# A change to a kernel

A Trainium2 kernel in raw Bass. Each change is traced through the code before it is run; then its result is given, and at the end why.

## The inputs

From the reference program:

~~~python
kernel_name = 'mk_xattn_ffn_d2_seqx_r8_c143a3'
~~~

The reference program's inputs, by name, type and shape:

~~~text
x: float32 [2, 256, 128]
ctx_1024: float32 [2, 512, 128]
mask_BxS2_bf1: bool [2, 512]
L0_xattn_Wq: float32 [128, 128]
L0_xattn_Wk: float32 [128, 128]
L0_xattn_Wv: float32 [128, 128]
L0_xattn_Wo: float32 [128, 128]
L0_xattn_bo: float32 [128]
L0_ffn_W_router: float32 [128, 8]
L0_ffn_b_router: float32 [8]
L0_ffn_W1: float32 [8, 128, 512]
L0_ffn_b1: float32 [8, 512]
L0_ffn_W2: float32 [8, 512, 128]
L0_ffn_b2: float32 [8, 128]
L1_xattn_cos: float32 [512, 32]
L1_xattn_sin: float32 [512, 32]
L1_xattn_ln_lat_g: float32 [128]
L1_xattn_ln_lat_b: float32 [128]
L1_xattn_ln_ctx_g: float32 [128]
L1_xattn_ln_ctx_b: float32 [128]
L1_xattn_Wq: float32 [128, 1024]
L1_xattn_Wkv: float32 [128, 2048]
L1_xattn_Wo: float32 [1024, 128]
L1_xattn_bo: float32 [128]
L1_ffn_weight: float32 [128, 128]
L1_ffn_bias: float32 [128]
~~~

## The kernel

This version passes the check below. Parts that the changes do not touch are left out, as marked.

~~~python
import math
from contextlib import ExitStack
import numpy as np
import concourse.bass as bass
from concourse import mybir
P = 128
B, S, S2, D = 2, 256, 512, 128
T, C = B * S, B * S2
TT, CT = T // P, C // P
QT, KT = S // P, S2 // P
H = 16
DK0 = D // H
DK1 = 64
HALF = DK1 // 2
PAIRS = H // 2
G = H // 4
# ... lines 17 to 25 stand in the diff
RING = 8
RING1 = 8
# ... lines 28 to 34 stand in the diff
    ALU, ACT, AX = mybir.AluOpType, mybir.ActivationFunctionType, mybir.AxisListType
    ctx = ExitStack()
    with ctx:
        def sb(name, shape, dt=f32):
            return ctx.enter_context(nc.sbuf_tensor(name, shape, dt))
        def sem(name):
            return ctx.enter_context(nc.semaphore(name))
        k_scr = nc.dram_tensor("k_scr", (B, DK0, NPART, H, S2), bf16, kind="Internal").ap()
        q_scr = nc.dram_tensor("q_scr", (B, NPART, P, S), bf16, kind="Internal").ap()
        m_scr = nc.dram_tensor("m_scr", (NPART, C), bf16, kind="Internal").ap()
        reg_k = sb("reg_k", [P, 8192])
        Ks = reg_k[:, :].bitcast(bf16).rearrange("p (b h t) -> p b h t", b=B, h=H)
        kst = reg_k[:, :].rearrange("p (b a t) -> p b a t", b=B, a=PAIRS)
        reg_q = sb("reg_q", [P, 4096])
        Qs = reg_q[:, :].bitcast(bf16).rearrange("p (b h t) -> p b h t", b=B, h=H)
# ... lines 50 to 54 left out
        qz = reg_p[:, 0:512].rearrange("p (t d) -> p t d", t=TT)
        qzb = reg_p[:, 512:768].bitcast(bf16).rearrange("p (t d) -> p t d", t=TT)
        qzT = reg_p[:, 768:1024].bitcast(bf16)
# ... lines 58 to 60 left out
        res = reg_z[:, 1536:2048]
        res2 = res[:, 0:S]
        kparts = reg_z[:, 2048:2048 + 768].bitcast(bf16).rearrange("p (j t) -> p j t", j=NPART)
        qparts = reg_z[:, 2816:2816 + 384].bitcast(bf16).rearrange("p (j t) -> p j t", j=NPART)
        kparts1 = reg_z[:, 3200:3200 + 768].bitcast(bf16).rearrange("p (j t) -> p j t", j=NPART)
        reg_y = sb("reg_y", [P, 384])
        qparts1 = reg_y[:, :].bitcast(bf16).rearrange("p (j t) -> p j t", j=NPART)
# ... lines 68 to 73 left out
        wv1 = reg_p[:, 7168:8192]
        v1 = sb("v1", [P, CT, H * DK1])
        v0 = sb("v0", [P, CT, H, DK0 + 1])
        ctx_tok = sb("ctx_tok", [P, CT, D])
        wq1 = ctx_tok[:, :, :].rearrange("p c d -> p (c d)")
        ctxT = sb("ctxT", [P, C])
        x = sb("x", [P, TT, D])
        xb = sb("xb", [P, TT, D])
        xb_flat = xb[:, :, :].rearrange("p t d -> p (t d)")
        y = sb("y", [P, TT, D])
        yT = sb("yT", [P, T])
        l0w = sb("l0w", [P, 4, D])
# ... lines 86 to 90 left out
        mask16 = sb("mask16", [16, C // 16], u8)
        mval = sb("mval", [16, 2, C // 16])
        mpart = sb("mpart", [16, NPART, C // 16], bf16)
        b2 = sb("b2", [E, D])
        small = sb("small", [P, 4 * D + 2 * E + E * FT + 4])
# ... lines 96 to 98 left out
        lncol = small[:, 3 * D + 2 * E + E * FT:3 * D + 2 * E + E * FT + 4]
        wf = small[:, 3 * D + 2 * E + E * FT + 4:4 * D + 2 * E + E * FT + 4]
        ident = sb("ident", [P, P])
        identb = sb("identb", [P, P], bf16)
# ... lines 103 to 105 left out
        onesb = sb("onesb", [NPART, S2], bf16)
        done_col = sb("done_col", [P, 1])
        warm = sb("warm", [P, 1])
        st = sb("st", [P, CT + TT, 6])
        mv = sb("mv", [P, CT + TT, 2])
        ve = sb("ve", [P, CT + TT])
# ... lines 112 to 119 stand in the diff
        wT = rs1[0:E, :, :].rearrange("p r q -> p (r q)")
        oT0 = yT
        gt = sb("gt", [P, QT, E, E])
# ... lines 123 to 128 left out
        qw = sb("qw", [P, 2, D], bf16)
        sc = sb("sc", [P, 8])
        st2 = [ctx.enter_context(nc.psum_tensor(f"st{i}", [P, 1024], f32)) for i in range(2)]
        b4, b5, b6, b7 = (ctx.enter_context(nc.psum_tensor(f"b{i}", [P, 512], f32)) for i in (4, 5, 6, 7))
        bank = [st2[0][:, 0:512], st2[0][:, 512:1024], st2[1][:, 0:512], st2[1][:, 512:1024],
                b4[:, :], b5[:, :], b6[:, :], b7[:, :]]
        in_x, in_w0, in_ctxT0, in_ctxT1, in_mask, in_maskb, in_ctx, in_wv, in_rope, in_wk, in_small, in_w1, in_w2, \
# ... lines 136 to 142 stand in the diff
        dve_step = sem("dve_step")
        normed = sem("normed")
        tr = sem("tr")
        k0_ps, q0_ps, v0_ps = sem("k0_ps"), sem("q0_ps"), sem("v0_ps")
        q0_f, v0_sb = sem("q0_f"), sem("v0_sb")
        kf_sb, parts, parts1 = sem("kf_sb"), sem("parts"), sem("parts1")
        mparts = sem("mparts")
        scr_k, scr_q = [sem(f"scr_k{b}") for b in range(B)], [sem(f"scr_q{b}") for b in range(B)]
        scr_m, mask_rows = sem("scr_m"), sem("mask_rows")
        stack = [[sem("stack0_0"), sem("stack0_1")], [sem("stack1")]]
        ctx_shift, ctx_normed = sem("ctx_shift"), sem("ctx_normed")
        ctxn = sem("ctxn")
# ... lines 155 to 162 stand in the diff
        yT_sb = sem("yT_sb")
        rt_lg, rt_ex, rt_w = sem("rt_lg"), sem("rt_ex"), sem("rt_w")
        h_ps, h_sb, y_ps, y_acc = sem("h_ps"), sem("h_sb"), sem("y_ps"), sem("y_acc")
        rot_m, rkey_sb = sem("rot_m"), sem("rkey_sb")
        kst_out = [[sem(f"kst{b}_out{i}") for i in range(2)] for b in range(B)]
        xbias, x_new = sem("xbias"), sem("x_new")
        q1_ps, q1_sb = sem("q1_ps"), sem("q1_sb")
# ... lines 170 to 175 stand in the diff
        maxima = [("mx", q, i) for q in range(QG) for i in range(4 * QT)]
# ... lines 177 to 186 stand in the diff
        tail = [[("t1", b * QT), ("t1", b * QT + 1), ("t2", b), ("wo", b), ("yt", b), ("rt", b), ("wt", b), ("b2", b)]
                for b in range(B)]
# ... lines 189 to 195 stand in the diff
            if u > 4 and u % 4 == 3:
                order.append(("pv", u // 4 - 1, 3))
            if u in tail_at:
# ... lines 199 to 203 left out
        for n in range(B * E):
# ... lines 205 to 215 left out
            if E - 1 <= n < E + 2:
                order.append(("ln1", 0, n - E + 1))
            if n == E + 2:
                order.append(("l1t", 0))
# ... lines 220 to 228 stand in the diff
            if g == 1:
                order.append(("ln1", 1, 1))
            if g == G + 1:
# ... lines 232 to 241 left out
        last = GROUPS - 1
        order += [("w1p", 0, 0, 4), ("o1", last, 0), ("os", last), ("rec", last), ("o1", last, 1), ("w1p", 1, 0, 4), ("w1p", 0, 4, 6),
                  ("w1p", 1, 4, 6), ("nrm", last), ("w1o", 1)]
# ... lines 245 to 251 stand in the diff
        def hidden(n, f):
            return bank[6 + f // 2][:, f % 2 * S:(f % 2 + 1) * S] if n >= B * E - 2 else bank[f][:, 0:S]
        def rotated(n):
# ... lines 255 to 258 left out
        def _(sp):
            def load(dst, src, s):
                sp.dma_start(dst, src).then_inc(s, 16)
            load(x[:, :, :], a["x"], in_x)
            load(ctx_tok[:, :, :], a["ctx"], in_ctx)
# ... lines 264 to 311 stand in the diff
            for i in range(G):
                b, a0 = i // (G // 2), 4 * (i % (G // 2))
                sp.wait_ge(rkey_sb, 2 * (2 * i + 2))
                for half in range(2):
                    for j in range(4):
                        r = j % 2 * DK1 + half * HALF
                        sp.dma_start(kst[r:r + HALF, b, a0 + j // 2:a0 + j // 2 + 3:2, :],
                                     shipped(i, half)[HALF * j:HALF * (j + 1), :, :]).then_inc(kst_out[b][i % 2], 16)
# ... lines 320 to 328 stand in the diff
            def link(ins):
                steps[0] += 1
                ins.then_inc(pool_step, 1)
                pool.wait_ge(pool_step, steps[0])
            nc.gpsimd.memset(onesb[:, :], 1.0).then_inc(ones_set, 1)
# ... lines 334 to 337 left out
            link(nc.gpsimd.affine_select(out=ident[:, :], in_=ident[:, :], compare_op=ALU.not_equal, fill=1.0,
                                         base=0, pattern=[[-1, P]], channel_multiplier=1))
            link(nc.gpsimd.tensor_copy(identb[:, :], ident[:, :]))
# ... lines 341 to 346 stand in the diff
                pool.wait_ge(stats, powers[0])
# ... lines 348 to 353 stand in the diff
            link(nc.gpsimd.tensor_tensor(mval[:, 1, :], mval[:, 0, :], mpart[:, 0, :], ALU.subtract))
            link(nc.gpsimd.tensor_copy(mpart[:, 1, :], mval[:, 1, :]))
# ... lines 356 to 362 stand in the diff
                ins.then_inc(parts1, 1)
                pool.wait_ge(parts1, done_parts[0])
            pool.wait_ge(kf_sb, 2)
# ... lines 366 to 373 left out
            part(nc.gpsimd.tensor_tensor(qparts1[:, 2, :], xb_flat[:, 0:S], qparts1[:, 1, :], ALU.subtract))
            pool.wait_ge(in_small, 16 * 2)
            nc.gpsimd.tensor_tensor(xb[:, :, :], x[:, :, :], bias0[:, None, :].broadcast_to([P, TT, D]),
# ... lines 377 to 389 stand in the diff
                    if i < 2:
                        power(QT)
                    if i != 1:
                        continue
                    pool.wait_ge(x_new, B + b + 1)
                    nc.gpsimd.tensor_tensor(xb[:, b * QT:(b + 1) * QT, :], x[:, b * QT:(b + 1) * QT, :],
                                            bias1[:, None, :].broadcast_to([P, QT, D]), ALU.add).then_inc(xbias, 1)
                elif kind == "kp":
                    n = item[1]
                    pool.wait_ge(rot_m, n + 1)
                    for half, op in ((0, ALU.subtract), (1, ALU.add)):
                        src = rot[:, n % G, half, :, :]
                        nc.gpsimd.tensor_tensor(rotated(n)[:, half, :], src[:, 0, :], src[:, 1, :], op).then_inc(rkey_sb, 1)
# ... lines 403 to 454 stand in the diff
                    values(item[1])
                elif kind == "st":
                    u = item[1]
# ... lines 458 to 462 left out
                    elif u == 11:
                        load(w2[:, :, :, :], a["w2"], in_w2)
                    elif u == 16:
                        load(wk1[:, :, :], a["wk1"].rearrange("p (n c) -> p n c", n=2 * G), in_wk)
# ... lines 467 to 472 stand in the diff
                    if g == 0:
                        act.wait_ge(stack[1][0], 16 * 2 * NPART)
                    nc.scalar.activation(o0[:, g, :], bank[6][:, 0:S], ACT.Copy).then_inc(o0_sb, 1)
# ... lines 476 to 480 left out
                elif kind == "hid":
                    n = item[1]
                    for f in range(FT):
# ... lines 484 to 486 left out
                        nc.scalar.activation(hT[:, n % 2, f, :], hidden(n, f), ACT.Relu,
                                             bias=b1[:, n % E, f:f + 1]).then_inc(h_sb, 1)
                elif kind == "l1t":
                    b = item[1]
                    act.wait_ge(misc_ps, misc[item])
                    nc.scalar.activation(yT[:, b * S:(b + 1) * S], bank[7][:, 0:S], ACT.Identity,
                                         scale=lncol[:, 0:1], bias=lncol[:, 1:2]).then_inc(misc_done, 1)
                elif kind == "q1":
# ... lines 495 to 498 left out
                    nc.scalar.activation(qp[:, g % 2, :, :], bank[7 if g == 1 else 6].rearrange("p (a q) -> p a q", a=2),
                                         ACT.Copy).then_inc(q1_sb, 1)
                elif kind == "s1":
# ... lines 502 to 504 left out
                    for u in (2 * n, 2 * n + 1):
# ... lines 506 to 509 left out
                        nc.scalar.activation(prob[:, u % RING1, :], st2[u % 2][:, :], ACT.Exp,
                                             scale=DK1 ** -0.5).then_inc(st_exp, 1)
        @block.vector
        def _(dve):
            steps = [0]
            def link(ins):
                steps[0] += 1
                ins.then_inc(dve_step, 1)
                dve.wait_ge(dve_step, steps[0])
            norms = [0]
            def norm_stats(src, first, tiles):
# ... lines 521 to 526 left out
                nc.vector.tensor_scalar_add(ve[:, CT:CT + tiles], mv[:, CT:CT + tiles, 1], EPS).then_inc(stats, 1)
# ... lines 528 to 538 left out
            def part(ins):
                done_parts[0] += 1
                ins.then_inc(parts, 1)
# ... lines 542 to 547 stand in the diff
            for c in range(CT):
                last = nc.vector.bn_stats(st[:, c, :], ctx_tok[:, c, :])
            link(last)
# ... lines 551 to 554 left out
            nc.vector.tensor_scalar_add(ve[:, 0:CT], mv[:, 0:CT, 1], EPS).then_inc(stats, 1)
            norms[0] += 1
            dve.wait_ge(in_maskb, 16)
            dve.wait_ge(k0_ps, 1)
            nc.vector.tensor_tensor(kf[:, 0:S2], bank[4], maskb[:, 0:S2], ALU.mult).then_inc(kf_sb, 1)
# ... lines 560 to 570 stand in the diff
            link(nc.vector.tensor_copy(qparts[:, 1, :], res2))
            part(nc.vector.tensor_tensor(qparts[:, 2, :], res2, qparts[:, 1, :], ALU.subtract))
            dve.wait_ge(k0_ps, 2)
            nc.vector.tensor_tensor(kf[:, S2:2 * S2], bank[5], maskb[:, S2:2 * S2], ALU.mult).then_inc(kf_sb, 1)
            nc.vector.memset(bank[6], 0.0).then_inc(o0_sb, 1)
            mx = 0
            for item in order:
                kind = item[0]
                if kind == "mx":
                    _, q, i = item
                    mx += 1
# ... lines 582 to 598 stand in the diff
                    o = bank[7].rearrange("p (h c) -> p h c", h=H)
                    link(nc.vector.reciprocal(rs0[:, t, :], o[:, :, DK0]))
                    nc.vector.tensor_tensor(on0[:, t, :, :], o[:, :, 0:DK0],
                                            rs0[:, t, :, None].broadcast_to([P, H, DK0]), ALU.mult).then_inc(misc_done, 1)
                elif kind == "t2":
                    b = item[1]
                    take(item)
                    nc.vector.tensor_copy(oT0[:, b * S:(b + 1) * S], bank[7][:, 0:S]).then_inc(misc_done, 1)
                elif kind in ("wo", "w1o"):
                    b = item[1]
                    dve.wait_ge(xbias, 1 if kind == "wo" else 1 + B)
# ... lines 610 to 612 left out
                    if item == ("w1o", 1):
# ... lines 614 to 616 left out
                        last.then_inc(misc_done, 1)
                    else:
                        nc.vector.tensor_tensor(x[:, b * QT:(b + 1) * QT, :],
                                                bank[7][:, 0:S].rearrange("p (t d) -> p t d", t=QT),
                                                xb[:, b * QT:(b + 1) * QT, :], ALU.add).then_inc(misc_done, 1)
                    dve.wait_ge(misc_done, misc[item])
                    nc.vector.tensor_copy(done_col[:, :], x[:, b * QT, 0:1]).then_inc(x_new, 1)
# ... lines 624 to 627 left out
                    if kind == "w1o":
                        dve.wait_ge(normed, norm[item])
                        nc.vector.tensor_reduce(sc[:, 3 * b:3 * b + 1], y[:, b * QT:(b + 1) * QT, :], AX.XY, ALU.max,
                                                apply_absolute_value=True).then_inc(sc_sb, 1)
                elif kind == "yt":
                    b = item[1]
                    take(item)
                    nc.vector.tensor_copy(yT[:, b * S:(b + 1) * S], bank[7][:, 0:S]).then_inc(misc_done, 1)
# ... lines 636 to 698 left out
                elif kind == "ln1":
                    _, b, i = item
# ... lines 701 to 706 left out
                elif kind == "s1":
                    n = item[1]
                    for u in (2 * n, 2 * n + 1):
# ... lines 710 to 719 left out
                        nc.vector.tensor_tensor(hsum[:, u % RING1, :], prob[:, u % RING1, 0:2 * S],
                                                prob[:, u % RING1, 2 * S:4 * S], ALU.add).then_inc(summed, 1)
                elif kind == "rec":
                    g = item[1]
                    dve.wait_ge(s1_ps, g + 1)
                    nc.vector.reciprocal(rs1[:, g % 2, :], bank[7][:, 0:S]).then_inc(rs_sb, 1)
                elif kind == "nrm":
# ... lines 727 to 729 left out
                    nc.vector.tensor_tensor(oT1[:, g // G, 2 * (g % G):2 * (g % G) + 2, :],
                                            bank[4 + g % 2].rearrange("p (a q) -> p a q", a=2),
                                            rs1[:, g % 2, None, :].broadcast_to([P, 2, S]), ALU.mult).then_inc(o1_sb, 1)
                    if g == 1:
                        nc.vector.tensor_reduce(sc[:, 1:2], wf[:, :], AX.X, ALU.add,
                                                apply_absolute_value=True).then_inc(sc_sb, 1)
                elif kind == "lnf":
                    norm_apply(y, x, 0, QT)
                    dve.wait_ge(normed, norm[("w1o", 0)])
                    nc.vector.tensor_reduce(sc[:, 0:1], y[:, 0:QT, :], AX.XY, ALU.max,
                                            apply_absolute_value=True).then_inc(sc_sb, 1)
# ... lines 741 to 743 left out
                    link(nc.vector.scalar_tensor_tensor(out=qw[:, 0, :], in0=wf[:, :], scalar=sc[:, 4:5],
                                                        in1=qw[:, 1, :], op0=ALU.is_gt, op1=ALU.subtract))
            dve.wait_ge(sc_ps, 1)
# ... lines 747 to 761 stand in the diff
                return nc.tensor.matmul(o, l, r, start=start, stop=stop)
            def transposes(src, first, tiles, dst):
                for t in range(tiles):
                    last = nc.tensor.transpose(dst[:, t * P:(t + 1) * P], src[:, first + t, :], ident[:, :])
                return last
            def values(n):
# ... lines 768 to 775 stand in the diff
                if misc[item] > 1:
                    pe.wait_ge(misc_done, misc[item] - 1)
            pe.wait_ge(in_w0, 16)
            pe.wait_ge(in_ctxT0, 16)
            mm(bank[4], l0w[:, 1, :], ctxT[:, 0:S2]).then_inc(k0_ps, 1)
# ... lines 781 to 800 stand in the diff
            sums_out, misc_out = 0, 0
            for item in order:
                kind = item[0]
# ... lines 804 to 808 left out
                elif kind == "mx":
                    _, q, i = item
                    b, h, t = q // G, 4 * (q % G) + i // QT, i % QT
# ... lines 812 to 836 stand in the diff
                        pe.wait_ge(st_exp, u - 1)
                    for k in range(KT):
                        last = mm(st2[u % 2][:, k * S:(k + 1) * S], Ks[0:ALL_ROWS, b, h, k * P:(k + 1) * P], Qs[0:ALL_ROWS, b, h, :])
                    last.then_inc(st_ps, 1)
                elif kind == "pv":
                    _, g, k = item
                    b = g // G
                    if k == 0:
                        pe.wait_ge(st_exp, 4 * g + 4)
                        pe.wait_ge(o0_sb, g + 1)
                    for j in range(4):
                        u = 4 * g + j
                        last = mm(bank[6][32 * j:32 * j + DK0 + 1, 0:S], v0[:, b * KT + k, u % H, :],
                                  prob[:, u % RING, k * S:(k + 1) * S], start=(k == 0), stop=(k == KT - 1))
                    if k == KT - 1:
                        last.then_inc(pv0, 1)
                elif kind == "t1":
                    t = item[1]
                    b, half = t // QT, t % QT
# ... lines 856 to 859 left out
                    last.then_inc(misc_ps, 1)
                elif kind == "t2":
# ... lines 862 to 865 left out
                    last.then_inc(misc_ps, 1)
                elif kind == "wo":
# ... lines 868 to 870 left out
                    last.then_inc(misc_ps, 1)
                elif kind in ("yt", "l1t"):
                    b = item[1]
                    pe.wait_ge(normed, norm[("wo", b) if kind == "yt" else ("ln1", b, 2)])
                    if sums_out:
                        pe.wait_ge(rs_sb, sums_out)
                    transposes(y, b * QT, QT, bank[7]).then_inc(misc_ps, 1)
                elif kind == "rt":
                    b = item[1]
                    pe.wait_ge(in_small, 16 * 2)
                    for t in range(QT):
                        last = mm(bank[7][:, t * E:(t + 1) * E], yT[:, (b * QT + t) * P:(b * QT + t + 1) * P], wr[:, :])
                    last.then_inc(misc_ps, 1)
# ... lines 884 to 971 left out
                elif kind == "o1":
                    _, g, half = item
# ... lines 974 to 988 left out
                elif kind == "os":
# ... lines 990 to 996 left out
                    for k in range(KT):
                        for j in range(4):
                            u = 4 * g + j
                            whole = u >= UNITS - 2
                            if k < (KT if whole else 2):
                                src = prob[:, u % RING1, :] if whole else hsum[:, u % RING1, :]
# ... lines 1003 to 1006 left out
                elif kind == "w1p":
                    _, t, first, end = item
# ... lines 1009 to 1017 left out
                elif kind == "w1o":
                    b = item[1]
                    if b == 0:
                        pe.wait_ge(in_wo, 16)
                        pe.wait_ge(rs_sb, sums_out)
                        pe.wait_ge(sc_sb, 1)
# ... lines 1024 to 1033 left out
                                      start=(p == 0), stop=(p == PAIRS - 1))
                    last.then_inc(misc_ps, 1)
            pe.wait_ge(misc_done, len(misc))
            for b in range(B):
# ... lines 1038 to 1051 stand in the diff
    v = {n: np.asarray(a) for n, a in inputs.items()}
    dh = np.arange(D).reshape(H, DK0).T.reshape(-1)
    wkv = v["L1_xattn_Wkv"]
    wo = v["L1_xattn_Wo"].reshape(G, 4, 2, HALF, D).transpose(0, 2, 1, 3, 4).reshape(H * DK1, D)
# ... lines 1056 to 1080 left out
~~~

## The check

Each version is built for the chip and then run in the instruction-level simulator with its race detector on. The run must end, and the outputs must be finite and agree with the reference within bounds. A version can fail by a data race, a semaphore race, a deadlock, NaN or inf, wrong values, a read of memory that it has not written, or a refusal by the build. The simulator fills memory that was never written with NaN and refuses most reads of bytes that still belong to an earlier tile.

## Change 1, to the kernel above

~~~diff
--- before.py
+++ after.py
@@ -17,9 +17,10 @@
 E, FF, FT = 8, 4 * D, 4
 NPART = 3
 STACK = NPART * DK0
-MASK_ROW = NPART * STACK
-MAX_ROW = MASK_ROW + NPART
-ALL_ROWS = MAX_ROW + NPART
+MAX_ROW = 0
+BLOCK = MAX_ROW + NPART
+MASK_ROW = BLOCK + NPART * STACK
+ALL_ROWS = MASK_ROW + NPART
 NEG = 1.0e10
 EPS = 1e-5
 CLIP = 11.0
@@ -28,7 +29,7 @@
 GROUPS = B * G
 UNITS = B * H
 QG = UNITS // 4
-EARLY = 6
+EARLY = 8
 MAGIC = 1.5 * 2.0 ** 23
 def build(nc, a, out):
     f32, bf16, u8 = mybir.dt.float32, mybir.dt.bfloat16, mybir.dt.uint8
@@ -112,8 +113,8 @@
         rstd = sb("rstd", [P, CT + TT])
         shift = sb("shift", [P, CT])
         nmax = sb("nmax", [P, QG, 4 * QT])
-        maxres = sb("maxres", [4 * QT, P])
-        maxpart = sb("maxpart", [4 * QT, G, NPART, P], bf16)
+        maxres = sb("maxres", [P, 4 * QT])
+        maxpart = sb("maxpart", [P, QG, NPART, 4 * QT], bf16)
         rs0 = sb("rs0", [P, TT, H])
         rs1 = sb("rs1", [P, 2, S])
         on0 = rs1[:, :, :].rearrange("p r (h d) -> p (r h) d", h=2 * H).rearrange("p (t h) d -> p t h d", t=TT)
@@ -136,7 +137,8 @@
             in_wq, in_wo = (sem("in_" + n) for n in (
                 "x", "w0", "ctxT0", "ctxT1", "mask", "maskb", "ctx", "wv", "rope", "wk", "small", "w1", "w2", "wq", "wo"))
         consts = sem("consts")
-        ones_set, in_ones = sem("ones_set"), sem("in_ones")
+        ones_set, in_ones, in_ones1 = sem("ones_set"), sem("in_ones"), sem("in_ones1")
+        zero_rows, one_rows = sem("zero_rows"), sem("one_rows")
         pool_step = sem("pool_step")
         stats = sem("stats")
         pow_done = sem("pow_done")
@@ -155,8 +157,7 @@
         v1_ps, v1_sb = sem("v1_ps"), sem("v1_sb")
         mx_ps, mx_done = sem("mx_ps"), sem("mx_done")
         misc_ps, misc_done = sem("misc_ps"), sem("misc_done")
-        mt_parts = sem("mt_parts")
-        max_rows = [sem(f"max_rows{q}") for q in range(QG)]
+        mx_split = sem("mx_split")
         st_ps, st_exp = sem("st_ps"), sem("st_exp")
         clipped, summed = sem("clipped"), sem("summed")
         pv0, o0_sb = sem("pv0"), sem("o0_sb")
@@ -170,6 +171,7 @@
         pv1, s1_ps, rs_sb, o1_sb = sem("pv1"), sem("s1_ps"), sem("rs_sb"), sem("o1_sb")
         sc_ps, sc_sb = sem("sc_ps"), sem("sc_sb")
         qz_sb, qz_ps, qzT_sb, f_ps, fin = (sem(n) for n in ("qz_sb", "qz_ps", "qzT_sb", "f_ps", "fin"))
+        out_scale = sem("out_scale")
         stored = sem("stored")
         block = ctx.enter_context(nc.Block())
         order = []
@@ -177,10 +179,13 @@
         def next_maxima(n):
             for _ in range(min(n, len(maxima))):
                 order.append(maxima.pop(0))
-                if order[-1][2] == 1 and order[-1][1]:
-                    order.append(("mt", order[-1][1] - 1))
-            if order[-1][0] == "st" and ("mt", QG - 1) not in order:
-                order.append(("mt", QG - 1))
+                _, q, i = order[-1]
+                if i % 2 and i < 4 and q:
+                    order.append(("mr", q - 1, i // 2))
+                if i == 4 * QT - 1:
+                    order.append(("ms", q))
+            if order[-1][0] == "st":
+                order.extend([("mr", QG - 1, half) for half in range(2) if ("mr", QG - 1, half) not in order][:1])
         for n in range(EARLY, 2 * CT):
             next_maxima(2)
             order.append(("v1", n))
@@ -189,7 +194,7 @@
         tail_at = dict(zip((20, 21, 22, 24, 27, 29), tail[0]))
         for u in range(UNITS):
             order.append(("st", u))
-            next_maxima(2 if u < 8 else 1)
+            next_maxima(1)
             if u > 4 and u % 4:
                 order.append(("pv", u // 4 - 1, u % 4 - 1))
             next_maxima(1)
@@ -220,9 +225,11 @@
             if n == B * E - 4:
                 order += [("q1", 0), ("q1", 1)]
         for g in range(1, GROUPS):
+            if g == 2:
+                order.append(("ln1", 1, 2))
             order.append(("s1", 2 * g))
-            if g < 3:
-                order.append(("ln1", 1, 2 * g - 2))
+            if g == 1:
+                order.append(("ln1", 1, 0))
             if g + 1 < GROUPS:
                 order.append(("q1", g + 1))
             order.append(("o1", g - 1, 0))
@@ -245,7 +252,7 @@
         misc = {}
         norm = {}
         for item in order:
-            if item[0] in ("mt", "t1", "t2", "wo", "yt", "rt", "wt", "b2", "kp", "l1t", "w1o"):
+            if item[0] in ("mr", "t1", "t2", "wo", "yt", "rt", "wt", "b2", "kp", "l1t", "w1o"):
                 misc[item] = len(misc) + 1
             if item[0] in ("wo", "w1o") or item[0] == "ln1" and item[2]:
                 norm[item] = 2 + len(norm)
@@ -264,48 +271,54 @@
             load(l0w[:, :, :], a["l0w"], in_w0)
             load(ctxT[:, 0:S2], a["ctxT"][:, 0:S2], in_ctxT0)
             load(maskb[:, :], a["mask"].broadcast_to([P, C]), in_maskb)
-            load(mask16[:, :], a["mask"].rearrange("a (p n) -> (a p) n", p=16), in_mask)
+            load(small[:, :], a["small"], in_small)
+            load(wv1, a["wv1"], in_wv)
             load(ctxT[:, S2:2 * S2], a["ctxT"][:, S2:2 * S2], in_ctxT1)
-            load(wv1, a["wv1"], in_wv)
-            load(small[:, :], a["small"], in_small)
             load(b2[:, :], a["b2"], in_small)
-            sp.wait_ge(mparts, 1)
-            sp.dma_start(m_scr.rearrange("j (p n) -> p j n", p=16), mpart[:, :, :]).then_inc(scr_m, 16)
+            def read_k(b, i, heads, s):
+                sp.dma_start(Ks[BLOCK + i * STACK:BLOCK + (i + 1) * STACK, b, heads, :].rearrange("p h t -> p (h t)"),
+                             k_scr[b, :, :, heads, :].rearrange("d j h t -> (d j) (h t)")).then_inc(s, 16)
+            def read_q(b, i, heads, s):
+                n = heads.stop - heads.start
+                sp.dma_start(Qs[BLOCK + i * STACK:BLOCK + (i + 1) * STACK, b, heads, :].rearrange("p h t -> p (h t)"),
+                             q_scr[b, i].rearrange("(d h) t -> d h t", h=H)[:, heads, :].rearrange("d h t -> d (h t)")[:, None, :]
+                             .broadcast_to([DK0, NPART, n * S])).then_inc(s, 16)
+            halves = [slice(n * H // 2, (n + 1) * H // 2) for n in range(2)]
+            whole = slice(0, H)
             for j in range(NPART):
                 sp.wait_ge(parts, j + 1)
                 sp.dma_start(k_scr[0, :, j], kparts[:, j, :]).then_inc(scr_k[0], 16)
+            sp.wait_ge(parts, NPART + 1)
+            sp.dma_start(q_scr[0].rearrange("i p t -> p i t"), qparts).then_inc(scr_q[0], 16)
+            sp.wait_ge(mparts, 1)
+            sp.dma_start(m_scr.rearrange("j (p n) -> p j n", p=16), mpart[:, :, :]).then_inc(scr_m, 16)
+            sp.wait_ge(scr_k[0], 16 * NPART)
+            for i in range(NPART):
+                read_k(0, i, halves[0], stack[0][0])
+            sp.wait_ge(scr_q[0], 16)
+            for i in range(NPART):
+                read_q(0, i, halves[0], stack[0][0])
             sp.wait_ge(scr_m, 16)
             for c in range(B):
                 sp.dma_start(Ks[MASK_ROW:MASK_ROW + NPART, c, :, :],
                              m_scr[:, None, c * S2:(c + 1) * S2].broadcast_to([NPART, H, S2])).then_inc(mask_rows, 16)
-            sp.wait_ge(parts, NPART + 1)
-            sp.dma_start(q_scr[0].rearrange("i p t -> p i t"), qparts).then_inc(scr_q[0], 16)
-            sp.wait_ge(scr_k[0], 16 * NPART)
-            for n in range(2):
-                heads = slice(n * H // 2, (n + 1) * H // 2)
-                for i in range(NPART):
-                    sp.dma_start(Ks[i * STACK:(i + 1) * STACK, 0, heads, :].rearrange("p h t -> p (h t)"),
-                                 k_scr[0, :, :, heads, :].rearrange("d j h t -> (d j) (h t)")).then_inc(stack[0][n], 16)
-                sp.wait_ge(scr_q[0], 16)
-                for i in range(NPART):
-                    sp.dma_start(Qs[i * STACK:(i + 1) * STACK, 0, heads, :].rearrange("p h t -> p (h t)"),
-                                 q_scr[0, i].rearrange("(d h) t -> d h t", h=H)[:, heads, :].rearrange("d h t -> d (h t)")[:, None, :]
-                                 .broadcast_to([DK0, NPART, H // 2 * S])).then_inc(stack[0][n], 16)
+            for i in range(NPART):
+                read_k(0, i, halves[1], stack[0][1])
+            for i in range(NPART):
+                read_q(0, i, halves[1], stack[0][1])
+            for j in range(NPART):
+                sp.wait_ge(parts1, j + 1)
+                sp.dma_start(k_scr[1, :, j], kparts1[:, j, :]).then_inc(scr_k[1], 16)
+            sp.wait_ge(parts1, NPART + 1)
+            sp.dma_start(q_scr[1].rearrange("i p t -> p i t"), qparts1).then_inc(scr_q[1], 16)
+            sp.wait_ge(ones_set, 1)
+            sp.dma_start(Ks[MAX_ROW:BLOCK, 1, :, :], onesb[:, None, :].broadcast_to([NPART, H, S2])).then_inc(in_ones1, 16)
             sp.wait_ge(scr_k[1], 16 * NPART)
             for i in range(NPART):
-                sp.dma_start(Ks[i * STACK:(i + 1) * STACK, 1, :, :].rearrange("p h t -> p (h t)"),
-                             k_scr[1].rearrange("d j h t -> (d j) (h t)")).then_inc(stack[1][0], 16)
+                read_k(1, i, whole, stack[1][0])
             sp.wait_ge(scr_q[1], 16)
             for i in range(NPART):
-                sp.dma_start(Qs[i * STACK:(i + 1) * STACK, 1, :, :].rearrange("p h t -> p (h t)"),
-                             q_scr[1, i].rearrange("(d h) t -> d (h t)", h=H)[:, None, :]
-                             .broadcast_to([DK0, NPART, H * S])).then_inc(stack[1][0], 16)
-            for q in range(QG):
-                b, h0 = q // G, 4 * (q % G)
-                sp.wait_ge(mt_parts, q + 1)
-                for j in range(NPART):
-                    sp.dma_start(Qs[MAX_ROW + j:MAX_ROW + j + 1, b, h0:h0 + 4, :].rearrange("j h (t n) -> j (h t) n", t=QT),
-                                 maxpart[:, q % G, j, :]).then_inc(max_rows[q], 16)
+                read_q(1, i, whole, stack[1][0])
             sp.wait_ge(tr, 3)
             sp.dma_start(wq1, a["wq1"]).then_inc(in_wq, 16)
             sp.wait_ge(st_ps, UNITS)
@@ -320,9 +333,10 @@
             for i in range(2):
                 sp.wait_ge(kst_out[1][i], 16 * 8)
             sp.dma_start(wo1, a["wo1"]).then_inc(in_wo, 16)
-            sp.wait_ge(fin, 1)
-            sp.dma_start(out.rearrange("t p d -> p t d"), qz[:, :, :]).then_inc(stored, 16)
-            sp.wait_ge(stored, 16)
+            for n in range(2):
+                sp.wait_ge(fin, n + 1)
+                sp.dma_start(out[n * QT:(n + 1) * QT].rearrange("t p d -> p t d"), qz[:, n * QT:(n + 1) * QT, :]).then_inc(stored, 16)
+            sp.wait_ge(stored, 16 * 2)
         @block.gpsimd
         def _(pool):
             steps = [0]
@@ -341,6 +355,7 @@
             nc.gpsimd.affine_select(out=tri[:, :, :], in_=tri[:, :, :], compare_op=ALU.is_ge, fill=0.0,
                                     base=-1, pattern=[[1, E], [-1, E]], channel_multiplier=0).then_inc(consts, 1)
             pool.wait_ge(consts, 1)
+            nc.gpsimd.memset(Qs[MAX_ROW:BLOCK, 1, :, :].bitcast(f32), 0.0).then_inc(zero_rows, 1)
             powers = [0]
             def power(tiles, first=CT):
                 powers[0] += 1
@@ -348,6 +363,7 @@
                 nc.gpsimd.tensor_tensor(rstd[:, first:first + tiles], ve[:, first:first + tiles],
                                         mhalf[:, :].broadcast_to([P, tiles]), ALU.pow).then_inc(pow_done, 1)
             power(TT)
+            power(CT, 0)
             pool.wait_ge(in_mask, 16)
             link(nc.gpsimd.tensor_scalar(mval[:, 0, :], mask16[:, :], NEG, NEG, ALU.mult, ALU.subtract))
             link(nc.gpsimd.tensor_copy(mpart[:, 0, :], mval[:, 0, :]))
@@ -356,7 +372,6 @@
             nc.gpsimd.tensor_tensor(mpart[:, 2, :], mval[:, 1, :], mpart[:, 1, :], ALU.subtract).then_inc(mparts, 1)
             pool.wait_ge(mparts, 1)
             link(nc.gpsimd.memset(v0[:, :, :, DK0:DK0 + 1], 1.0))
-            power(CT, 0)
             done_parts = [0]
             def part(ins):
                 done_parts[0] += 1
@@ -377,13 +392,7 @@
                                     ALU.add).then_inc(xbias, 1)
             for item in order:
                 kind = item[0]
-                if kind == "mt":
-                    pool.wait_ge(misc_done, misc[item])
-                    dst = maxpart[:, item[1] % G, :, :]
-                    link(nc.gpsimd.tensor_copy(dst[:, 1, :], maxres[:, :]))
-                    nc.gpsimd.tensor_tensor(dst[:, 2, :], maxres[:, :], dst[:, 1, :], ALU.subtract).then_inc(mt_parts, 1)
-                    pool.wait_ge(mt_parts, item[1] + 1)
-                elif kind == "wo":
+                if kind == "wo":
                     power(QT)
                 elif kind == "ln1":
                     _, b, i = item
@@ -403,52 +412,53 @@
                 elif kind == "w1o":
                     b = item[1]
                     power(QT)
-                    pool.wait_ge(x_new, 2 * B + b + 1)
+                    pool.wait_ge(sc_sb, 2 + b)
                     nc.gpsimd.tensor_tensor(xb[:, b * QT:(b + 1) * QT, :], x[:, b * QT:(b + 1) * QT, :],
                                             bias2[:, None, :].broadcast_to([P, QT, D]), ALU.add).then_inc(xbias, 1)
         @block.scalar
         def _(act):
             def load(dst, src, s):
                 act.dma_start(dst, src).then_inc(s, 16)
+            load(mask16[:, :], a["mask"].rearrange("a (p n) -> (a p) n", p=16), in_mask)
             act.wait_ge(ones_set, 1)
-            act.dma_start(Ks[MAX_ROW:ALL_ROWS, :, :, :].rearrange("j b h n -> j (b h) n"),
-                          onesb[:, None, :].broadcast_to([NPART, B * H, S2])).then_inc(in_ones, 16)
-            act.dma_start(Qs[MASK_ROW:MAX_ROW, :, :, :].rearrange("j b (g h) n -> j (b g) (h n)", h=2),
+            act.dma_start(Qs[MASK_ROW:ALL_ROWS, :, :, :].rearrange("j b (g h) n -> j (b g) (h n)", h=2),
                           onesb[:, None, :].broadcast_to([NPART, B * H // 2, S2])).then_inc(in_ones, 16)
+            nc.scalar.activation(Ks[MAX_ROW:BLOCK, 0, :, :].bitcast(f32), onesb[:, :].bitcast(f32)[:, None, :]
+                                 .broadcast_to([NPART, H, S2 // 2]), ACT.Copy).then_inc(one_rows, 1)
             act.wait_ge(consts, 1)
             nc.scalar.activation(warm[:, :], mhalf[:, :], ACT.Exp)
             def values(n):
                 act.wait_ge(v1_ps, n + 1)
                 nc.scalar.activation(v1[:, n // 2, 512 * (n % 2):512 * (n % 2) + 512], bank[n % 4],
                                      ACT.Copy).then_inc(v1_sb, 1)
+            def normalise(i):
+                for c in range(4 * i, 4 * i + 4):
+                    last = nc.scalar.activation(ctx_tok[:, c, :], ctx_tok[:, c, :], ACT.Identity, scale=rstd[:, c:c + 1],
+                                                bias=shift[:, c:c + 1])
+                last.then_inc(ctx_normed, 1)
+            def values0(i):
+                act.wait_ge(v0_ps, i + 1)
+                nc.scalar.activation(v0[:, 4 * i:4 * i + 4, :, 0:DK0],
+                                     bank[2 + i].rearrange("p (c h d) -> p c h d", c=4, h=H),
+                                     ACT.Copy).then_inc(v0_sb, 1)
+            def context(i):
+                act.wait_ge(tr, 2 + i)
+                nc.scalar.activation(ctxT[:, 512 * i:512 * i + 512], bank[7 * i], ACT.Identity,
+                                     scale=lncol[:, 2:3], bias=lncol[:, 3:4]).then_inc(ctxn, 1)
             act.wait_ge(tr, 1)
             nc.scalar.activation(yT[:, :], bank[7], ACT.Copy).then_inc(yT_sb, 1)
             act.wait_ge(q0_ps, 1)
             nc.scalar.activation(qf, bank[6], ACT.Copy, scale=1.0 / math.sqrt(DK0)).then_inc(q0_f, 1)
             act.wait_ge(ctx_shift, 1)
-            for c in range(CT):
-                last = nc.scalar.activation(ctx_tok[:, c, :], ctx_tok[:, c, :], ACT.Identity, scale=rstd[:, c:c + 1],
-                                            bias=shift[:, c:c + 1])
-                if c % 4 == 3:
-                    last.then_inc(ctx_normed, 1)
-            for i in range(2):
-                act.wait_ge(v0_ps, i + 1)
-                nc.scalar.activation(v0[:, 4 * i:4 * i + 4, :, 0:DK0],
-                                     bank[2 + i].rearrange("p (c h d) -> p c h d", c=4, h=H),
-                                     ACT.Copy).then_inc(v0_sb, 1)
+            normalise(0)
+            values0(0)
+            normalise(1)
             act.wait_ge(in_small, 16 * 2)
-            for i in range(2):
-                act.wait_ge(tr, 2 + i)
-                nc.scalar.activation(ctxT[:, 512 * i:512 * i + 512], bank[i], ACT.Identity,
-                                     scale=lncol[:, 2:3], bias=lncol[:, 3:4]).then_inc(ctxn, 1)
-            for j in range(NPART):
-                act.wait_ge(parts1, j + 1)
-                act.dma_start(k_scr[1, :, j], kparts1[:, j, :]).then_inc(scr_k[1], 16)
+            context(0)
+            values0(1)
+            context(1)
             for n in range(EARLY):
                 values(n)
-                if n == 1:
-                    act.wait_ge(parts1, NPART + 1)
-                    act.dma_start(q_scr[1].rearrange("i p t -> p i t"), qparts1).then_inc(scr_q[1], 16)
             for item in order:
                 kind = item[0]
                 if kind == "v1":
@@ -467,6 +477,11 @@
                     elif u == 18:
                         load(reg_r[:, :], a["rope"], in_rope)
                     nc.scalar.activation(prob[:, u % RING, :], st2[u % 2][:, :], ACT.Exp).then_inc(st_exp, 1)
+                elif kind == "mr" and item[2] == 0:
+                    b, h0 = item[1] // G, 4 * (item[1] % G)
+                    act.wait_ge(misc_ps, misc[item])
+                    nc.scalar.activation(Qs[MAX_ROW:BLOCK, b, h0:h0 + 2, :].rearrange("j h q -> j (h q)"),
+                                         bank[7][0:NPART, :], ACT.Copy).then_inc(misc_done, 1)
                 elif kind == "pv" and item[2] == KT - 1:
                     g = item[1]
                     act.wait_ge(pv0, g + 1)
@@ -542,6 +557,7 @@
                 dve.wait_ge(parts, done_parts[0])
             def take(item):
                 dve.wait_ge(misc_ps, misc[item])
+            nc.vector.memset(Qs[MAX_ROW:BLOCK, 0, :, :].bitcast(f32), 0.0).then_inc(zero_rows, 1)
             dve.wait_ge(in_x, 16)
             norm_stats(x, 0, TT)
             dve.wait_ge(in_ctx, 16)
@@ -560,11 +576,11 @@
             dve.wait_ge(kf_sb, 1)
             part(nc.vector.tensor_copy(kparts[:, 0, :], kf[:, 0:S2]))
             link(nc.vector.tensor_tensor(res, kf[:, 0:S2], kparts[:, 0, :], ALU.subtract))
-            part(nc.vector.tensor_copy(kparts[:, 1, :], res))
-            part(nc.vector.tensor_tensor(kparts[:, 2, :], res, kparts[:, 1, :], ALU.subtract))
             dve.wait_ge(pow_done, 2)
             nc.vector.scalar_tensor_tensor(out=shift[:, :], in0=mv[:, 0:CT, 0], scalar=-1.0, in1=rstd[:, 0:CT],
                                            op0=ALU.mult, op1=ALU.mult).then_inc(ctx_shift, 1)
+            part(nc.vector.tensor_copy(kparts[:, 1, :], res))
+            part(nc.vector.tensor_tensor(kparts[:, 2, :], res, kparts[:, 1, :], ALU.subtract))
             dve.wait_ge(q0_f, 1)
             link(nc.vector.tensor_copy(qparts[:, 0, :], qf[:, 0:S]))
             link(nc.vector.tensor_tensor(res2, qf[:, 0:S], qparts[:, 0, :], ALU.subtract))
@@ -582,17 +598,20 @@
                     dve.wait_ge(mx_ps, mx)
                     nc.vector.tensor_reduce(nmax[:, q, i:i + 1], bank[4 + mx % 2], AX.X, ALU.max,
                                             negate=True).then_inc(mx_done, 1)
-                elif kind == "mt":
+                elif kind == "ms":
                     q = item[1]
+                    dve.wait_ge(mx_done, mx)
+                    link(nc.vector.tensor_copy(maxpart[:, q, 0, :], nmax[:, q, :]))
+                    link(nc.vector.tensor_tensor(maxres[:, :], nmax[:, q, :], maxpart[:, q, 0, :], ALU.subtract))
+                    link(nc.vector.tensor_copy(maxpart[:, q, 1, :], maxres[:, :]))
+                    nc.vector.tensor_tensor(maxpart[:, q, 2, :], maxres[:, :], maxpart[:, q, 1, :],
+                                            ALU.subtract).then_inc(mx_split, 1)
+                    dve.wait_ge(mx_split, q + 1)
+                elif kind == "mr" and item[2] == 1:
+                    b, h0 = item[1] // G, 4 * (item[1] % G) + 2
                     take(item)
-                    src = bank[7][0:4 * QT, 0:P]
-                    dst = maxpart[:, q % G, :, :]
-                    if q >= G:
-                        dve.wait_ge(max_rows[q - G], 16 * NPART)
-                    if q:
-                        dve.wait_ge(mt_parts, q)
-                    link(nc.vector.tensor_copy(dst[:, 0, :], src))
-                    nc.vector.tensor_tensor(maxres[:, :], src, dst[:, 0, :], ALU.subtract).then_inc(misc_done, 1)
+                    nc.vector.tensor_copy(Qs[MAX_ROW:BLOCK, b, h0:h0 + 2, :].rearrange("j h q -> j (h q)"),
+                                          bank[7][0:NPART, :]).then_inc(misc_done, 1)
                 elif kind == "t1":
                     t = item[1]
                     take(item)
@@ -747,15 +766,22 @@
             link(nc.vector.tensor_reduce(sc[:, 1:2], bank[7][:, 0:2 * P], AX.X, ALU.max))
             link(nc.vector.tensor_scalar_mul(sc[:, 5:6], sc[:, 1:2], 1.0 / 127.0))
             link(nc.vector.reciprocal(sc[:, 6:7], sc[:, 5:6]))
-            link(nc.vector.tensor_scalar(qz[:, :, :], y[:, :, :], sc[:, 6:7], MAGIC, ALU.mult, ALU.add))
-            nc.vector.tensor_scalar(qzb[:, :, :], qz[:, :, :], MAGIC, -128.0, ALU.subtract, ALU.max).then_inc(qz_sb, 1)
-            link(nc.vector.tensor_tensor(sc[:, 7:8], sc[:, 5:6], sc[:, 2:3], ALU.mult))
-            dve.wait_ge(qz_ps, 1)
-            nc.vector.tensor_scalar(qzT[:, :], bank[4].bitcast(bf16)[:, 0:T], 127.0, None, ALU.min).then_inc(qzT_sb, 1)
+            for n in range(2):
+                t = slice(n * QT, (n + 1) * QT)
+                link(nc.vector.tensor_scalar(qz[:, t, :], y[:, t, :], sc[:, 6:7], MAGIC, ALU.mult, ALU.add))
+                nc.vector.tensor_scalar(qzb[:, t, :], qz[:, t, :], MAGIC, -128.0, ALU.subtract, ALU.max).then_inc(qz_sb, 1)
+            nc.vector.tensor_tensor(sc[:, 7:8], sc[:, 5:6], sc[:, 2:3], ALU.mult).then_inc(out_scale, 1)
+            for n in range(2):
+                dve.wait_ge(qz_ps, n + 1)
+                nc.vector.tensor_scalar(qzT[:, n * S:(n + 1) * S], bank[4 + n].bitcast(bf16)[:, 0:S], 127.0, None,
+                                        ALU.min).then_inc(qzT_sb, 1)
+            dve.wait_ge(out_scale, 1)
             dve.wait_ge(xbias, 1 + 2 * B)
-            dve.wait_ge(f_ps, 1)
-            nc.vector.scalar_tensor_tensor(out=qz[:, :, :], in0=bank[6].rearrange("p (t d) -> p t d", t=TT),
-                                           scalar=sc[:, 7:8], in1=xb[:, :, :], op0=ALU.mult, op1=ALU.add).then_inc(fin, 1)
+            for n in range(2):
+                t = slice(n * QT, (n + 1) * QT)
+                dve.wait_ge(f_ps, n + 1)
+                nc.vector.scalar_tensor_tensor(out=qz[:, t, :], in0=bank[2 * n][:, 0:S].rearrange("p (t d) -> p t d", t=QT),
+                                               scalar=sc[:, 7:8], in1=xb[:, t, :], op0=ALU.mult, op1=ALU.add).then_inc(fin, 1)
         @block.tensor
         def _(pe):
             def mm(o, l, r, start=True, stop=True):
@@ -768,8 +794,8 @@
                 pe.wait_ge(ctxn, 2 if n >= CT else 1)
                 if n >= 4:
                     pe.wait_ge(v1_sb, n - 3)
-                elif n == 1:
-                    pe.wait_ge(ctxn, 2)
+                elif n >= 2:
+                    pe.wait_ge(v0_sb, n - 1)
                 mm(bank[n % 4], ctxT[:, (n // 2) * P:(n // 2 + 1) * P],
                    wv1[:, 512 * (n % 2):512 * (n % 2) + 512]).then_inc(v1_ps, 1)
             def free(item):
@@ -781,20 +807,23 @@
             pe.wait_ge(consts, 1)
             pe.wait_ge(normed, 1)
             transposes(y, 0, TT, bank[7]).then_inc(tr, 1)
-            pe.wait_ge(yT_sb, 1)
-            mm(bank[6], l0w[:, 0, :], yT[:, :]).then_inc(q0_ps, 1)
-            pe.wait_ge(in_ctxT1, 16)
-            mm(bank[5], l0w[:, 1, :], ctxT[:, S2:2 * S2]).then_inc(k0_ps, 1)
-            for i in range(2):
+            def values0(i):
                 for c in range(4):
                     ct = 4 * i + c
                     last = mm(bank[2 + i][:, c * D:(c + 1) * D], ctxT[:, ct * P:(ct + 1) * P], l0w[:, 2, :])
                 last.then_inc(v0_ps, 1)
-            for i in range(2):
+            def context(i):
                 pe.wait_ge(ctx_normed, i + 1)
-                transposes(ctx_tok, 4 * i, 4, bank[i]).then_inc(tr, 1)
+                transposes(ctx_tok, 4 * i, 4, bank[7 * i]).then_inc(tr, 1)
+            values0(0)
+            pe.wait_ge(yT_sb, 1)
+            mm(bank[6], l0w[:, 0, :], yT[:, :]).then_inc(q0_ps, 1)
+            context(0)
+            pe.wait_ge(in_ctxT1, 16)
+            mm(bank[5], l0w[:, 1, :], ctxT[:, S2:2 * S2]).then_inc(k0_ps, 1)
+            values0(1)
+            context(1)
             pe.wait_ge(in_wv, 16)
-            pe.wait_ge(v0_sb, 2)
             for n in range(EARLY):
                 values(n)
             mx = 0
@@ -812,25 +841,29 @@
                     if q == 0 and i == 0:
                         pe.wait_ge(kf_sb, 2)
                         pe.wait_ge(mask_rows, 16 * B)
-                        pe.wait_ge(in_ones, 16 * 2)
+                        pe.wait_ge(in_ones, 16)
+                        pe.wait_ge(one_rows, 1)
+                        pe.wait_ge(zero_rows, 2)
                     if i == 0 and q < G:
                         pe.wait_ge(stack[0][q // 2], 16 * 2 * NPART)
                     elif i == 0:
                         pe.wait_ge(stack[1][0], 16 * 2 * NPART)
+                        pe.wait_ge(in_ones1, 16)
                     mx += 1
                     if mx > 2:
                         pe.wait_ge(mx_done, mx - 2)
-                    mm(bank[4 + mx % 2], Qs[0:MAX_ROW, b, h, t * P:(t + 1) * P], Ks[0:MAX_ROW, b, h, :]).then_inc(mx_ps, 1)
-                elif kind == "mt":
-                    q = item[1]
-                    pe.wait_ge(mx_done, (q + 1) * 4 * QT)
-                    nc.tensor.transpose(bank[7][0:4 * QT, 0:P], nmax[:, q, :],
-                                        ident[:, :]).then_inc(misc_ps, 1)
+                    mm(bank[4 + mx % 2], Qs[0:ALL_ROWS, b, h, t * P:(t + 1) * P], Ks[0:ALL_ROWS, b, h, :]).then_inc(mx_ps, 1)
+                elif kind == "mr":
+                    _, q, half = item
+                    pe.wait_ge(mx_split, q + 1)
+                    for i in range(4):
+                        last = mm(bank[7][0:NPART, i * P:(i + 1) * P], maxpart[:, q, :, 4 * half + i], identb[:, :])
+                    last.then_inc(misc_ps, 1)
                 elif kind == "st":
                     u = item[1]
                     b, h = u // H, u % H
                     if u % 4 == 0:
-                        pe.wait_ge(max_rows[u // 4], 16 * NPART)
+                        pe.wait_ge(misc_done, misc[("mr", u // 4, 1)])
                     if u == 0:
                         pe.wait_ge(v1_sb, 2 * CT)
                     if u >= 2:
@@ -1038,14 +1071,17 @@
                 pe.wait_ge(sc_sb, 2 + b)
                 last = mm(bank[7][:, b * P:(b + 1) * P], sc[:, 3 * b:3 * b + 1].broadcast_to([P, P]), ident[:, :])
             last.then_inc(sc_ps, 1)
-            pe.wait_ge(qz_sb, 1)
-            for t in range(TT):
-                last = nc.tensor.transpose(bank[4].bitcast(bf16)[:, t * P:(t + 1) * P], qzb[:, t, :], identb[:, :])
-            last.then_inc(qz_ps, 1)
-            pe.wait_ge(qzT_sb, 1)
-            for t in range(TT):
-                last = mm(bank[6][:, t * D:(t + 1) * D], qzT[:, t * P:(t + 1) * P], qw[:, 0, :])
-            last.then_inc(f_ps, 1)
+            for n in range(2):
+                pe.wait_ge(qz_sb, n + 1)
+                for t in range(QT):
+                    last = nc.tensor.transpose(bank[4 + n].bitcast(bf16)[:, t * P:(t + 1) * P], qzb[:, n * QT + t, :],
+                                               identb[:, :])
+                last.then_inc(qz_ps, 1)
+            for n in range(2):
+                pe.wait_ge(qzT_sb, n + 1)
+                for t in range(QT):
+                    last = mm(bank[2 * n][:, t * D:(t + 1) * D], qzT[:, (n * QT + t) * P:(n * QT + t + 1) * P], qw[:, 0, :])
+                last.then_inc(f_ps, 1)
 def kernel(**inputs):
     import concourse.bacc as bacc
     from concourse.bass_utils import run_bass_kernel_spmd
~~~

### Trace

1. Hunks in order.
- Constants: MAX_ROW=0, BLOCK=3, MASK_ROW=75, ALL_ROWS=78; EARLY 6 to 8.
- `maxres` and `maxpart` become token-major.
- Semaphores: `in_ones1`, `zero_rows`, `one_rows`, `mx_split` and `out_scale` are added; `mt_parts` and `max_rows` go.
- Order: `mr` and `ms` replace `mt`; fewer maxima per unit; `ln1` moves.
- SP: loads and scratch transfers are reordered, `parts1` stores move here from ACT, and the output is stored in halves.
- Pool: zero memset added, `power(CT, 0)` moved ahead of the mask work, `mt` removed, `w1o` waits on `sc_sb`.
- ACT: mask load, one rows, a reordered prologue, half of `mr`.
- DVE: zero memset, earlier `shift`, `ms`, half of `mr`, split tail.
- PE: reordered prologue, new waits, `mr`, split tail.

2. Do the row blocks fit together? STACK=24, so the three blocks take rows 3 to 74 and the masks 75 to 77. Qs rows 0 to 2 are zeroed for batch 0 by DVE and batch 1 by Pool. Ks rows 0 to 2 are ones through ACT (batch 0) and `in_ones1` (batch 1). PE waits `one_rows` 1, `zero_rows` 2, `in_ones` 16, and `in_ones1` once q reaches 4. A maxima product over `0:ALL_ROWS` therefore adds zero times one. The fp32 view of paired bf16 ones passes through an ACT Copy at one width. All compute operands start at partition 0.

3. Is the max row correctly placed? For each i, `maxpart[:, q, :, 4 * half + i]` is a [128, 3] stationary operand against `identb`, giving [3, 128] at columns 128i. Entry 4*half+i is head 2*half+i//2, token tile i%2, which matches `j (h q)` over two heads of 256. Half 0 goes to `h0`, half 1 to `h0+2`. The width is 512 fp32, one bank. Each matmul starts its own group and nothing accumulates, so clearing the bits is harmless.

4. Are those writes after the zero-row reads? The q maxima on PE raise `mx_ps`; DVE reduces, then `ms` waits `mx_done`, raises `mx_split`, and PE waits it before `mr`. ACT and DVE wait `misc_ps`. The chain closes the write against the maxima reads. `maxres` reuse is closed by `dve.wait_ge(mx_split, q + 1)`.

5. Can a unit wait for an `mr` not yet in order? EARLY=8 leaves n=8..15, which place 16 maxima. Each unit then adds two. Before unit 4q there are 16+8q; `mr` (q,1) follows maximum number 8q+12. At u=24 all 64 are used: the `st` branch puts (7,0) at u=24 and (7,1) at u=25, before u=28. No cycle.

6. Prologue banks. `context(0)` uses bank 0, `context(1)` bank 7 after `yT_sb`. Value 0 waits `ctxn` 1; value 2 waits `v0_sb` 1; value 3 waits `v0_sb` 2; value 4 waits `v1_sb` 1. Values 0 to 7 read ctxT tiles 0 to 3 only, written by `context(0)`; values 8 to 15 wait `ctxn` 2. The raw ctxT reads by k0 and v0 precede the transposes on PE, where matmuls complete in order as the Trainium skill's TensorE page states. `mr` first writes bank 7 after 12 maxima or so, past value 8's `ctxn` 2 wait.

7. What rode on the moved `power(CT, 0)`? Pool writes `link(nc.gpsimd.memset(v0[:, :, :, DK0:DK0 + 1], 1.0))`. The link raises only `pool_step`, which only Pool waits. Formerly `power(CT, 0)` came after it, so `pow_done` 2, `ctx_shift`, `ctx_normed` carried the memset to PE. Now `power(CT, 0)` stands before the mask arithmetic and the memset follows `mparts`. `pow_done` 2 says nothing about the ones column.

8. Does another signal replace it? The reader is `pv`: `v0[:, b * KT + k, u % H, :]`, all nine columns, waiting `st_exp` and `o0_sb`. `v0_sb` covers ACT's columns 0 to 7 only. After the memset Pool raises `parts1`, `xbias`, and later powers. ACT formerly waited `parts1` in its prologue before the values, so `v1_sb` also carried the order. Those waits now sit on SP, behind the `stack[0]` reads. SP passes the order on only through `stack[1][0]` and `in_ones1`. `zero_rows` and `mparts` are raised before the memset, so `mask_rows` does not carry it.

9. Does PE meet `stack[1][0]` before the first `pv`? That wait is at q=4, i=0, the 33rd maximum. `("pv", 0, 0)` is appended in u=5 after 16+10+1=27 maxima, which is q=3, i=2. At u=6, k=1 comes after 29. At u=7, k=2 comes after 31 and k=3 after 32, still q=3, i=7. All four chunks of group 0 precede the 33rd maximum. In the old order there were 20 maxima before the units and three per unit, so 37 stood before the first `pv`; that third path has gone as well.

10. Could DVE carry it? `o0_sb` 1 comes from the DVE bank-6 memset. DVE's printed Pool waits up to there are `pow_done` for the two early powers, both now ahead of the memset. The maxima and `mr` add waits on PE only. `xbias` is waited at `wo`, after u=20. Part of ACT's `st` body (near `load(w2...)`) and a few PE loop lines are left out; a `parts1`-derived wait for a load at u up to 3, for instance, would close this, and no printed line shows one. By time, the memset is likely finished well before unit 5, so the values would be right, but nothing printed orders the two accesses.

11. Tail, briefly. `qz_ps`, `qzT_sb`, `f_ps` and `fin` each count two; banks 4, 5, 0 and 2 have last readers whose results PE has already consumed. `sc[:, 7:8]` is closed by `out_scale`. Pool's `sc_sb` 2+b wait follows its `power(QT)`, so the norm can proceed. `stored` reaches 32 before the end.

12. Weighing: layout, counts and tail close. The one open place is the ones column of v0, whose three former paths to PE (the power chain, ACT's `parts1`, the early `stack[1]`) are all removed or late. The forecast is a data race between Pool's memset and PE's first `pv` matmuls, with doubt left only by the omitted lines.

Verdict before the run: it fails with a data race (chance of passing: 17 in 100).

### Result

The version failed with a data race.

~~~text
RaceCondition: Single-core race (core 0)
READ(v0) without proper synchronization with prior op WRITE(v0) which is Pool instruction #22, but this READ is only synchronized with Pool instructions through #21.
Prior Instruction I-185 :  PL Memset wait:S[mparts]>=1 out=[dt.float32@v0_set+8:[[1152, 128], [9, 128]]] mode=Const constant=1065353216  update:S[pool_step]++1
Current Instruction I-1784 :  PE Matmult wait:S[o0_sb]>=1 out=[dt.float32@b6_set:[[512, 9], [1, 256]]] in=[dt.float32@reg_p_set:[[8192, 128], [1, 256]], dt.float32@v0_set:[[1152, 128], [1, 9]]] start_tensor_calc=True stop_tensor_calc=False tile_size=(128, 32) tile_position=(0, 0) 
~~~

## Trying a fix

Steps 7 to 9 found this fault. READ(v0) is I-1784, the PE matmul into b6 waiting `o0_sb`; it is synchronized with Pool only through #21. WRITE(v0) is I-185, the memset of column 8, Pool #22. The memset has to stand ahead of `power(CT, 0)` again.

~~~diff
--- before.py
+++ after.py
@@ -357,4 +357,5 @@
             pool.wait_ge(consts, 1)
             nc.gpsimd.memset(Qs[MAX_ROW:BLOCK, 1, :, :].bitcast(f32), 0.0).then_inc(zero_rows, 1)
+            link(nc.gpsimd.memset(v0[:, :, :, DK0:DK0 + 1], 1.0))
             powers = [0]
             def power(tiles, first=CT):
@@ -372,5 +373,4 @@
             nc.gpsimd.tensor_tensor(mpart[:, 2, :], mval[:, 1, :], mpart[:, 1, :], ALU.subtract).then_inc(mparts, 1)
             pool.wait_ge(mparts, 1)
-            link(nc.gpsimd.memset(v0[:, :, :, DK0:DK0 + 1], 1.0))
             done_parts = [0]
             def part(ins):
~~~

Pool now waits for the memset through `pool_step` before either power. `pow_done` 2 carries it to DVE, `ctx_shift` to ACT and `ctx_normed` to PE before any `pv`. ACT's `values0` writes only columns 0 to 7 of `v0`, no semaphore total changes, and the moved memset and its `pool_step` wait depend only on Pool's own earlier work, so no new cycle arises. The remaining risk is a second fault that this race hid, likeliest in the reordered banks, the `sc_sb` wait or the split tail. Chance of passing: 80 in 100.

The patched version passed the check.

The run confirms the cure in the simulator; the patched version was not run on a chip. The patch restores the lost order and keeps the rest of the change, but both powers now queue behind the `v0` memset. The cause's "has to stand ahead of `power(CT, 0)`" is too strong: a semaphore raised by the memset and waited on by PE before the first `pv` would also do. No hunk of the change was tested alone.

## Why change 1 failed

The deciding rule comes from the message and the Trainium skill's overview: engines run in parallel, and a semaphore has to order them. Before the change, the power chain, ACT's `parts1` waits, an early `stack[1][0]` wait and the path from Pool's `mt_parts` through SP to `max_rows[0]` all did so.

The hazard therefore exists on a chip. The memset probably ends long before the read, so whether a run would go wrong is open (not run); a late memset would leave unset softmax denominators.

The trace in hindsight. Steps 7 to 9 decided it: the lost carrier, no replacement, and a `stack[1][0]` wait that comes too late. Recounted: 27, 29, 31 and 32 maxima before the four chunks, and 37 in the old order.

Step 6 is false in "after 12 maxima or so": `("mr", 0, 0)` follows the tenth maximum; its conclusion stands.

Step 8 is false in "only through `stack[1][0]` and `in_ones1`": SP's later transfers, such as the `wq1` load raising `in_wq`, carry the order too, but they are issued after the batch 1 reads.

Step 12 is false in "three former paths". There was a fourth: Pool raised `mt_parts` after the memset, SP waited for it before the transfers that raise `max_rows[0]`, and PE waited for `max_rows[0]` before unit 0. The change removes that path too, so the verdict stands.

Steps 10 and 11 rested partly on left-out lines. The message settles step 10's doubt, since PE did not yet have the memset's completion. The patched version's pass settles the remaining layout and tail doubts for the simulator.

To carry over. When an instruction that raises a semaphore is moved ahead of a neighbour, or a wait is removed or moved to another queue, list every access whose completion that semaphore used to carry to other engines. Then find, before the first conflicting access, a wait or a chain of waits that still covers each one.
